# A change to a kernel

A Trainium2 kernel in raw Bass. Each change is traced through the code before it is run; then its result is given, and at the end why.

## The inputs

From the reference program:

~~~python
kernel_name = 'mk_flamingo_gated_d2_seqx_r8_46d15c'
~~~

The reference program's inputs, by name, type and shape:

~~~text
x: float32 [2, 256, 128]
ctx_1024: float32 [2, 512, 128]
mask_1x1xSxS2_bk0: bool [1, 1, 256, 512]
mask_BxSxS2_bk1: bool [2, 256, 512]
g_xattn: float32 [2]
g_ffn: float32 [2]
L0_xattn_Wq: float32 [128, 128]
L0_xattn_bq: float32 [128]
L0_xattn_Wk: float32 [128, 128]
L0_xattn_bk: float32 [128]
L0_xattn_Wv: float32 [128, 128]
L0_xattn_bv: float32 [128]
L0_xattn_Wo: float32 [128, 128]
L0_xattn_bo: float32 [128]
L0_ffn_weight: float32 [128, 128]
L1_xattn_W_Q: float32 [1024, 128]
L1_xattn_b_Q: float32 [1024]
L1_xattn_W_K: float32 [1024, 128]
L1_xattn_b_K: float32 [1024]
L1_xattn_W_V: float32 [1024, 128]
L1_xattn_b_V: float32 [1024]
L1_xattn_W_out: float32 [128, 1024]
L1_xattn_b_out: float32 [128]
L1_ffn_Wg: float32 [128, 32]
L1_ffn_W1: float32 [32, 128, 64]
L1_ffn_W2: float32 [32, 64, 128]
L1_ffn_W3: float32 [32, 128, 64]
L1_ffn_Ws1: float32 [128, 128]
L1_ffn_Ws2: float32 [128, 128]
L1_ffn_Ws3: float32 [128, 128]
~~~

## The kernel

This version passes the check below. Parts that the changes do not touch are left out, as marked.

~~~python
import concourse.bass as bass
from concourse import mybir
from contextlib import ExitStack
F32 = mybir.dt.float32
F32R = mybir.dt.float32r
BF16 = mybir.dt.bfloat16
U8 = mybir.dt.uint8
ALU = mybir.AluOpType
ACT = mybir.ActivationFunctionType
X = mybir.AxisListType.X
P = 128
B, SQ, SK = 2, 256, 512
TOK = B * SQ
NT = TOK // P
NC = B * SK // P
NQ = SQ // P
NK = SK // P
LN_EPS = 1e-5
COL, NCOLS = {}, 0
for _name, _n in (("bq0", 1), ("bk0", 1), ("bq00", 1), ("bk00", 1), ("bq1", 8), ("bk1", 8), ("gates", 4), ("lo_k", 1), ("lo_q", 1),
                  ("neg_half", 4), ("bv0", 1), ("bv1", 8)):
    COL[_name], NCOLS = slice(NCOLS, NCOLS + _n), NCOLS + _n
FAR = 1.7e38
EXPERTS, HID, TOP = 32, 64, 4
CAP = 4 * TOK * TOP // EXPERTS
PAIRS = EXPERTS // 2
HALVES = PAIRS + 1
LEAD = 6
NS, NP, NCOL = 3, 6, 8
NV = 4
NV1 = 3
NKQ = 3
class Block:
    def __init__(self, m, layer, b, g, first):
        self.m, self.layer, self.b, self.g, self.first = m, layer, b, g, first
        self.heads, self.width, self.depth = ((4, 32, 8), (2, 64, 64))[layer]
        self.groups = (4, 8)[layer]
        self.units = self.heads * NQ
        self.end = first + self.units
        last = layer == 1 and b == B - 1 and g == self.groups - 1
        self.mix_at = self.end + (1 if last else (2, 3)[layer])
        late = layer == 1 and b == B - 1 and g >= self.groups - 2
        self.copy_at = self.mix_at + (2 if layer == 1 and not late else 1)
        self.out_at = self.copy_at + (0 if last else 1)
def make_blocks():
    blocks, first = [], 0
    for layer in range(2):
        for b in range(B):
            for g in range((4, 8)[layer]):
                blocks.append(Block(len(blocks), layer, b, g, first))
                first = blocks[-1].end
    return blocks
BLOCKS = make_blocks()
TOTAL = BLOCKS[-1].end
EXPERTS_AT = TOTAL - 1
QUADS = PAIRS // 2
STEPS = QUADS + 1
LN01_AT = 6
L1_AT = BLOCKS[8].first
Y_DONE = {(k.layer, k.b): k.out_at + 1 for k in BLOCKS if k.g == k.groups - 1}
LATE_JOBS = {"ln": 7, "logits": 8, "rank": 11, "turn_gate": 14}
LATE_ROUTER = {3: (0, 1), 5: (3,), 9: (6, 10), 11: (11, 12)}
HIDDEN_AT = {e: (e,) for e in range(2 * STEPS)}
HIDDEN_AT.update({STEPS: (), STEPS + 1: (STEPS, STEPS + 1)})
JOB_BANKS = 4
TWO_BANKS_AT = 60
def make_plan():
    before = [("k", 0), ("ln", 0, 0), ("kn", 0), ("q", 0), ("qn", 0)]
    plan = {1: [("v0", 0)]}
    for k in BLOCKS[8:]:
        plan.setdefault(k.first - (14 if k.m == 9 else 12 if k.m == 10 else 13 if k.g or k.b else 15), []).append(("k", k.m))
        plan.setdefault(k.first - (12 if k.m == 8 else 11), []).append(("q", k.m))
    for n, name in enumerate(("kn", "qn", "v0")):
        plan.setdefault(LN01_AT + (7, 9, 15)[n], []).append((name, 1))
    for two in range(8):
        for half in range(2):
            plan.setdefault(BLOCKS[8 + 2 * two].first - 4 + 4 * half, []).append(("v1", two, half))
# ... lines 78 to 82 left out
        for o, job in ((1, ("turn_x", b)), (3, ("rotate", b)), (7, ("turn_xq", b)), (9, ("ffn", b)),
                       (14, ("ln", 2, b))):
            plan.setdefault(Y_DONE[0, b] + o, []).append(job)
    after = {}
# ... lines 87 to 110 left out
    after = {o: tuple(js) for o, js in after.items()}
    return before, plan, after, number, place, highs
BEFORE, PLAN, AFTER, NUMBER, PLACE, HIGHS = make_plan()
SECOND_BANK = next(j for j in PLACE if PLACE[j] == (1, 1))
MORE_ON_ACT = (36, 40, 42, 46, 48, 68, 70, 78, 80, 102, 110, 112)
GATE_SLOTS = 4
RING = 3
LAG = 3
WEIGHTS_AT = dict(zip((88, 90, 92, 94, 96, 98, 106, 107, 109, 110, 112, 113, 115, 116, 118, 119, 122, 123, 124, 125, 126, 127), range(22)))
WEIGHTS_LATER = {0: (22,), 1: (23, 24), 2: (25, 26)}
def on_act(u):
    return u % 2 == 1 or u in MORE_ON_ACT
SPLIT_AT = dict(zip((23, 33, 42, 49, 54, 58, 62, 66, 70, 74, 77, 80),
                    [("ctx", 0), ("ctx", 1)] + [("w1", g) for g in range(8)] + [("ctx", 2), ("ctx", 3)]))
EXPERT_PIECES = (slice(0, 6), slice(6, 12), slice(12, HALVES))
PIECES_FROM = 14
MASKS_AT = (16, 26, 35, 41)
VALUES_AT = {4: (0, (0, 1, 2, 3)), 28: (1, (0, 1)), 37: (1, (2, 3))}
def mixes(k):
    return k.b + 1 if k.layer == 0 else k.m - 5
def turns_of_stack0(m):
    return m // 4 + (1 if m % 4 else 0)
def turns_of_stack(m):
    return (m - 8) // NKQ + 1
def turn_home(u):
    return u % 3 if u < L1_AT else u % 2
def score_home(u):
    return u % 3 if u < L1_AT else (u + 1) % 2
def maxed_before(u):
    return max((v + 1 for v in range(u) if score_home(v) == score_home(u)), default=0)
def copies_before(i, u):
    return (u - i + 2) // 3
def unit(u):
    k = [k for k in BLOCKS if k.first <= u < k.end][0]
    return (k, *divmod(u - k.first, NQ))
def build(nc, a, out):
    ctx = ExitStack()
    with ctx:
        def sb(name, shape, dt=F32):
            return ctx.enter_context(nc.sbuf_tensor(name, shape, dt))
        def sem(name):
            return ctx.enter_context(nc.semaphore(name))
        bank = [ctx.enter_context(nc.psum_tensor(f"bank{i}", [P, 512], F32)) for i in range(8)]
# ... lines 154 to 158 left out
        u_bank, v_bank, moe_bank = (bank[0], bank[2]), (bank[1], bank[3], bank[5]), (bank[4], bank[7])
        ident = sb("ident", [P, P])
# ... lines 161 to 167 left out
        tanh_g = sb("tanh_g", [P, 4])
        warm = sb("warm", [P, 1])
        x_sb = sb("x_sb", [P, NT, P])
# ... lines 171 to 178 left out
        tmp = sb("tmp", [P, NQ, P])
# ... lines 180 to 246 left out
        def w1_part(n, g):
            return (w1_early if g < 4 else w1_late)[:, g % 4, n, :, :]
        def w1_values(n, g):
            return (w1_early if g < 4 else w1_late)[:, g % 4:g % 4 + 2, n, 2, :]
# ... lines 251 to 256 left out
        yT = tmp[:, :, :].rearrange("p t c -> p (t c)")
# ... lines 258 to 262 left out
        def expert_step(low, which, d):
            if d < QUADS:
                return homes[3 * d + which][:, 256 * low:256 * low + 256]
            c = 256 * (which % 2) + 128 * low
            return homes[3 * d + which // 2][:, c:c + 128]
        def expert_part(low, which, p):
            d, i = divmod(p, 2)
            return expert_step(low, which, d)[:, i * P:(i + 1) * P]
# ... lines 271 to 309 left out
        y_used = sem("y_used")
# ... lines 311 to 315 left out
        late_sc_ready = sem("late_sc_ready")
        sel_ready = sem("sel_ready")
        wgt_ready = sem("wgt_ready")
        gate_staged = sem("gate_staged")
        gate_loaded = [sem(f"gate_loaded{i}") for i in range(GATE_SLOTS)]
        u_ready = sem("u_ready")
        v_ready = sem("v_ready")
        silu_ready = sem("silu_ready")
        prod_ready = sem("prod_ready")
        hid_ready = sem("hid_ready")
        high_hid_ready = sem("high_hid_ready")
        low_hid_ready = sem("low_hid_ready")
        last_low_ready = sem("last_low_ready")
        weights_split = sem("weights_split")
        yT_ready = sem("yT_ready")
        y_turned = sem("y_turned")
        down_done = sem("down_done")
        stored = sem("stored")
        BY_DVE, BY_POOL = ((0, 0), (3, 1)), ((0, 1), (2, 0), (2, 1), (3, 0))
        LN = {(0, 0): 0, (0, 1): 1, (1, 0): 2, (2, 0): 3, (1, 1): 4, (2, 1): 5, (3, 0): 6, (3, 1): 7}
        def ln_tiles(n, b):
            return range(NQ * b, NQ * b + NQ)
        def normed_rows(n, b):
            return (xn_ready, NQ * (BY_DVE.index((n, b)) + 1)) if (n, b) in BY_DVE else (xn_by_pool, NQ * (BY_POOL.index((n, b)) + 1))
        def gated(e):
            return e + 1 - (e + 1) // STEPS
        def jobs_done(groups):
            return 1 + max(n for j, n in NUMBER.items() if (j[0] in ("k", "q") and j[1] - 16 in groups)
                           or (j[0] == "v1" and 2 * j[1] - 8 in groups))
        def freed(job):
            return job_free[PLACE[job][0]], PLACE[job][1] + 1
        staged_k = nc.dram_tensor("staged_k", (B, P, 2, SK), F32R, kind="Internal").ap()
        staged_gate = nc.dram_tensor("staged_gate", (B, PAIRS, 2, SQ), F32, kind="Internal").ap()
        staged_q = nc.dram_tensor("staged_q", (B, P, 4, SQ), F32R, kind="Internal").ap()
        block = ctx.enter_context(nc.Block())
        @block.sync
        def _(sp):
            sp.dma_start(x_sb[:, 0:NQ, :], a["x"][:, 0:NQ, :]).then_inc(ld["x0"], 16)
            sp.dma_start(ctxT[:, 0:SK], a["ctxT"][:, 0:SK]).then_inc(ld["ctx0"], 16)
            sp.dma_start(w0T[:, 0:2, :], a["w0T"][:, 0:2, :]).then_inc(ld["w0"], 16)
            sp.dma_start(fw[:, :], a["L0_ffn_weight"]).then_inc(ld["fw"], 16)
            sp.dma_start(m0_u8[:, :, :], a["mask0"]).then_inc(ld["m0"], 16)
            sp.dma_start(w0T[:, 2:4, :], a["w0T"][:, 2:4, :]).then_inc(ld["w0v"], 16)
            sp.dma_start(x_sb[:, NQ:NT, :], a["x"][:, NQ:NT, :]).then_inc(ld["x1"], 16)
            sp.dma_start(ctxT[:, SK:2 * SK], a["ctxT"][:, SK:2 * SK]).then_inc(ld["ctx1"], 16)
            sp.dma_start(bo0[:, :], a["L0_xattn_bo"].partition_broadcast(P)).then_inc(ld["bo0"], 16)
            sp.dma_start(had[:, :], a["hadamard"]).then_inc(ld["had"], 16)
            def stage_k0(b):
                sp.wait_ge(*freed(("kn", b)))
                for low, src in ((0, k1_high[:, b, :]), (1, k1_low[:, b, :])):
                    sp.dma_start(staged_k[b, :, low, :].bitcast(F32), src.bitcast(F32)).then_inc(k_staged[b], 16)
            def stage_q0(b):
                sp.wait_ge(*freed(("qn", b)))
                for low in range(2):
                    sp.dma_start(staged_q[b, :, low::2, :].bitcast(F32),
                                 q1_split[:, b, low, :].bitcast(F32).unsqueeze(1).to_broadcast([P, 2, SQ])).then_inc(q_staged[b], 16)
            def stack_k0(k):
                i, c = k.m % 4, 32 * k.g
                sp.wait_ge(k_staged[k.b], 32)
                if k.m >= 4:
                    sp.wait_ge(scored, BLOCKS[k.m - 4].end)
                sp.dma_start(k0[:, i, :].bitcast(F32),
                             staged_k[k.b, c:c + 32, :, :].bitcast(F32).rearrange("c j k -> (c j) k").unsqueeze(1)
                             .to_broadcast([64, 2, SK])).then_inc(stacked0[i], 16)
            def stack_q0(k):
                i, c = k.m % 4, 32 * k.g
                sp.wait_ge(q_staged[k.b], 32)
                if k.m >= 4:
                    sp.wait_ge(scored, BLOCKS[k.m - 4].end)
                for h in range(4):
                    sp.dma_start(q0[32 * h:32 * h + 32, i, h, :].bitcast(F32),
                                 staged_q[k.b, c + 8 * h:c + 8 * h + 8, :, :].bitcast(F32)
                                 .rearrange("c j q -> (c j) q")).then_inc(stacked0[i], 16)
# ... lines 389 to 405 left out
            def stack_k(k):
                i, s = k.m % 2, k.m % NKQ
                sp.wait_ge(*freed(("k", k.m)))
                sp.wait_ge(scored, BLOCKS[k.m - NKQ].end)
                for h in range(2):
                    sp.dma_start(k1_both[own[h], s, h, :].bitcast(F32), k1_low[own[h], i, :].bitcast(F32)).then_inc(k_stacked[s][h], 16)
                    sp.dma_start(k1_both[own[1 - h], s, h, :].bitcast(F32), k1_high[own[h], s, :].bitcast(F32)).then_inc(k_stacked[s][h], 16)
            def stack_q(k):
                i, s = k.m % 2, k.m % NKQ
                sp.wait_ge(high_ready, HIGHS["q", k.m])
                sp.wait_ge(scored, BLOCKS[k.m - NKQ].end)
                for h in range(2):
                    sp.dma_start(q1[own[h], s, h, :, :].bitcast(F32),
                                 q1_split[own[h], i, 0, :].bitcast(F32).unsqueeze(1).to_broadcast([64, 2, SQ])).then_inc(q_stacked[s][h], 16)
                    if h == 0:
                        sp.wait_ge(*freed(("q", k.m)))
                    sp.dma_start(q1_both[own[1 - h], s, h, :].bitcast(F32),
                                 q1_split[own[h], i, 1, :].bitcast(F32)).then_inc(q_stacked[s][h], 16)
# ... lines 424 to 429 left out
                            w, name, part = (we1, we3, we2)[n % 3], ("we1", "we3", "we2")[n % 3], EXPERT_PIECES[n // 3]
                            sp.wait_ge(job_done, NUMBER["out", B - 1] + 1)
                            sp.wait_ge(ctx_split, 2 * B)
                            sp.wait_ge(w1_split, 8)
                            sp.wait_ge(mask_ready[1], B * NQ)
                            sp.dma_start(w[:, part, :], a[name][:, part, :]).then_inc(ld[f"moe{n // 3}"], 16)
            def load_gates(b, d):
                n = b * QUADS + d
                if n >= GATE_SLOTS:
                    b_old, d_old = divmod(n - GATE_SLOTS, QUADS)
                    sp.wait_ge(hid_ready, b_old * STEPS + d_old + 1)
                for h in range(2):
                    sp.dma_start(gate_rows[n % GATE_SLOTS][own[h], :].rearrange("p (i t) -> p i t", i=2),
                                 staged_gate[b, 2 * d:2 * d + 2, h, :].partition_broadcast(HID)).then_inc(gate_loaded[n % GATE_SLOTS], 16)
            def store(b):
                sp.wait_ge(y_used, 3 + b)
                sp.dma_start(out.rearrange("b (t p) d -> p b t d", p=P)[:, b, :, :],
                             x_sb[:, NQ * b:NQ * b + NQ, :]).then_inc(stored, 16)
            sp.wait_ge(job_done, jobs_done(range(8)))
            for b in range(B):
                sp.wait_ge(*freed(("turn_gate", b)))
                sp.dma_start(staged_gate[b].rearrange("p h t -> (p h) t"), gateT[b]).then_inc(gate_staged, 16)
                sp.wait_ge(gate_staged, 16 * (b + 1))
                for d in range(QUADS):
                    load_gates(b, d)
            for b in range(B):
                store(b)
            sp.wait_ge(stored, 16 * B)
        @block.gpsimd
        def _(pool):
            late = [0]
            def publish_late(ins):
                late[0] += 1
                ins.then_inc(late_ready, 1)
                pool.wait_ge(late_ready, late[0])
            def power_of(n, b):
                pool.wait_ge(var_ready, LN[n, b] + 1)
                ts = ln_tiles(n, b)
                cols = slice(ts[0], ts[-1] + 1)
                pool.tensor_tensor(rstd[:, cols], veps[:, cols], neg_half[:, cols], ALU.pow).then_inc(rstd_ready, 1)
            def rows_of(n, b):
                if (n, b) in BY_POOL:
                    pool.wait_ge(rstd_ready, LN[n, b] + 1)
                    for i in ln_tiles(n, b):
                        pool.tensor_scalar(xn[:, i, :], x_sb[:, i, :], mv[:, i, 0:1], rstd[:, i:i + 1],
                                           ALU.subtract, ALU.mult).then_inc(xn_by_pool, 1)
            def rstd_of(n, b):
                power_of(n, b)
                rows_of(n, b)
            def norm(u):
                pool.wait_ge(recipped, u + 1)
                p = probs[:, u % NP, :]
                pool.tensor_scalar(p, p, rsum[:, u % NCOL:u % NCOL + 1], 1.0, ALU.mult, ALU.mult).then_inc(normed, 1)
            splits = [0]
            def split(high, low, full, ready):
                splits[0] += 1
                pool.tensor_scalar(high, full, 1.0, 1.0, ALU.mult, ALU.mult).then_inc(split_step, 1)
                pool.wait_ge(split_step, splits[0])
                pool.tensor_tensor(low, full, high.bitcast(F32), ALU.subtract).then_inc(ready, 1)
            def split_part(what, n):
                if what == "ctx":
                    if n % 2 == 0:
                        pool.wait_ge(ld[f"ctx{n // 2}"], 16)
                    c = slice(n * SQ, (n + 1) * SQ)
                    split(ctx_high[:, c], ctx_low[:, c], ctxT[:, c], ctx_split)
                else:
                    pool.wait_ge(ld["w1"], 16)
                    if n == 4:
                        pool.wait_ge(scored, TOTAL // 2)
                    split(w1_part(0, n), w1_part(1, n), w1_full[:, n, :, :], w1_split)
# ... lines 500 to 514 left out
            def low_hid(e):
                if e >= 2 * STEPS - 2:
                    return
                cols = 2 * SQ if e % STEPS < QUADS else SQ
                pool.wait_ge(high_hid_ready, e + 1)
                if e >= RING:
                    pool.wait_ge(down_done, e + 1 - RING)
                pool.tensor_tensor(hid_low[:, e % RING, 0:cols], hidT[:, e % RING, 0:cols], hid_high[:, e % RING, 0:cols].bitcast(F32),
                                   ALU.subtract).then_inc(low_hid_ready, 1)
# ... lines 524 to 530 left out
            pool.wait_ge(ld["m0"], 16)
            pool.tensor_scalar(mask0[:, :, :], m0_u8[:, :, :], FAR, -FAR, ALU.mult, ALU.add).then_inc(mask_ready[0], 1)
            publish_late(pool.memset(q0[:, 2:4, :, :].bitcast(F32), 0.0))
            publish_late(pool.memset(val[:, 1:NV, :, :], 0.0))
            def values(b, g):
                if b:
                    pool.wait_ge(mixed, g + 1)
                pool.wait_ge(*freed(("v0", b)))
                cols_of = [x[:, :, :].rearrange("p k (h j c) -> p k h j c", h=4, j=4)[:, :, :, g, :] for x in (val[:, g, :, :], v_flat)]
                pool.tensor_scalar(cols_of[0], cols_of[1], 1.0, 1.0, ALU.mult, ALU.mult).then_inc(val_ready, 1)
            def scale_bias(layer):
                pool.wait_ge(tanh_ready, 1)
                pool.wait_ge(*((ld["bo1"], 32) if layer else (ld["bo0"], 16)))
                bo = (bo0, bo1)[layer]
                pool.tensor_scalar(bo[:, :], bo[:, :], tanh_g[:, layer:layer + 1], 1.0, ALU.mult, ALU.mult).then_inc(bias_scaled, 1)
            def add_bias(layer, b):
                pool.wait_ge(bias_scaled, layer + 1)
                pool.wait_ge(*normed_rows(2 * layer, b))
                x = x_sb[:, NQ * b:NQ * b + NQ, :]
                pool.tensor_tensor(x, x, (bo0, bo1)[layer][:, :].unsqueeze(1).to_broadcast([P, NQ, P]), ALU.add).then_inc(biased, 1)
            for t in range(-LEAD, TOTAL):
                for b in range(B):
# ... lines 553 to 600 left out
        def _(act):
# ... lines 602 to 604 left out
            def exp(u):
                act.wait_ge(maxed, u + 1)
                if u >= NP:
                    act.wait_ge(turned, u - NP + 1)
                if u >= NCOL:
                    act.wait_ge(recipped, u - NCOL + 1)
                c = u % NCOL
                act.activation(probs[:, u % NP, :], masked[:, u % NS, :], ACT.Exp, scale=-1.0,
                               bias=neg_max[:, c:c + 1], accum_out=sums[:, c:c + 1]).then_inc(exped, 1)
            def copy_turned(u):
                k, h, qt = unit(u)
                act.wait_ge(turned, u + 1)
                if k.m >= 2:
                    act.wait_ge(mixed, k.m - 1)
                i = turn_home(u)
                act.activation(probsT[:, k.m % 2, h, :, qt * P:qt * P + P],
                               (turn_bank if k.layer else turn_bank0)[i][:, :].rearrange("p (k q) -> p k q", q=P),
                               ACT.Copy).then_inc((copied if k.layer else copied0)[i], 1)
            def mix_copy(k):
                n = mixes(k)
                act.wait_ge(mixed, k.m + 1)
                if n in (3, 4):
                    act.wait_ge(job_done, NUMBER["out", n - 3] + 1)
                elif n > 4:
                    act.wait_ge(projected_out, n - 4)
                bias = bv1[:, k.g:k.g + 1] if k.layer else bv0[:, 0:1]
                act.activation(mixT[:, n % 2, :], mix_bank[:, 0:SQ], ACT.Identity, bias=bias).then_inc(mix_copied, 1)
            def job(j):
                name, n = j[0], NUMBER[j]
                if name in ("v0", "v1", "ffn", "rank", "rotate", "out") or j == ("ln", 0, 0):
# ... lines 635 to 663 left out
                elif name == "ln":
                    ts = ln_tiles(*j[1:])
                    c = slice(ts[0] * P, (ts[-1] + 1) * P)
                    if j[1] == 2:
                        act.activation(x1_high[:, c], job_bank[:, 0:SQ], ACT.Copy).then_inc(x1_high_ready, 1)
                    elif j[1] == 3:
                        act.activation(xnT[:, 0, c], job_bank[:, 0:SQ], ACT.Copy).then_inc(half_done, 1)
                        act.activation(x1_high[:, c], job_bank[:, 0:SQ], ACT.Copy).then_inc(x1_high_ready, 1)
                    else:
                        act.activation(xnT[:, j[1] % 3, c], job_bank[:, 0:SQ], ACT.Copy).then_inc(free, 1)
                elif name == "turn_x":
                    act.activation(xnT[:, 1, j[1] * SQ:(j[1] + 1) * SQ], job_bank[:, 0:SQ], ACT.Copy).then_inc(free, 1)
                elif name == "turn_fw":
                    act.activation(fwT[:, :], job_bank[:, 0:P], ACT.Copy).then_inc(free, 1)
                elif name == "turn_xq":
                    act.activation(xqT[:, :], job_bank[:, 0:SQ], ACT.Copy).then_inc(free, 1)
                elif name == "logits":
                    if j[1]:
# ... lines 682 to 693 left out
                elif name == "turn_gate":
                    act.activation(gateT[j[1]], job_bank[0:EXPERTS, 0:SQ], ACT.Copy).then_inc(free, 1)
            act.wait_ge(warm_ready, 1)
            act.activation(warm[:, :], warm[:, :], ACT.Exp)
            act.wait_ge(ld["cols"], 16)
            for j in BEFORE:
                job(j)
            act.activation(tanh_g[:, :], gates[:, :], ACT.Tanh).then_inc(tanh_ready, 1)
            def attend(t):
                for k in BLOCKS:
                    if t == k.copy_at and (k.layer or k.g == 3):
                        mix_copy(k)
                for j in PLAN.get(t - 1, ()):
                    job(j)
                if 0 <= t + LEAD - 2 < TOTAL:
                    exp(t + LEAD - 2)
                if 0 <= t - 1 < TOTAL and on_act(t - 1):
                    copy_turned(t - 1)
            for t in range(-LEAD, EXPERTS_AT):
                attend(t)
                if t == EXPERTS_AT - 1:
                    act.activation(warm[:, :], warm[:, :], ACT.Silu)
            def high_hid(e):
                cols = 2 * SQ if e % STEPS < QUADS else SQ
                act.wait_ge(hid_ready, e + 1)
                if e >= RING:
                    act.wait_ge(down_done, e + 1 - RING)
                act.activation(hid_high[:, e % RING, 0:cols], hidT[:, e % RING, 0:cols], ACT.Copy).then_inc(high_hid_ready, 1)
            def copy_y(b):
                act.wait_ge(down_done, (b + 1) * STEPS)
                if b:
                    act.wait_ge(y_turned, b)
                act.activation(yT, moe_bank[b][:, 0:SQ], ACT.Copy).then_inc(yT_ready, 1)
            for b in range(B):
                for p in range(HALVES):
                    e, n = b * STEPS + p // 2, b * HALVES + p
                    if b == 0 and p % 2 == 0:
                        attend(EXPERTS_AT + p)
                        attend(EXPERTS_AT + p + 1)
                    if p % 2 == 0:
                        wide = 2 * SQ if p < PAIRS else SQ
                        act.wait_ge(u_ready, e + 1)
                        if e >= 2:
                            act.wait_ge(hid_ready, e - 1)
                        act.activation(silu[:, e % 2, 0:wide], u_bank[e % 2][:, 0:wide], ACT.Silu).then_inc(silu_ready, 1)
                        if n + 1 == LATE_JOBS["ln"]:
                            job(("ln", 3, 1))
                        if n == LATE_JOBS["logits"] + 2:
                            job(("logits", 1))
                        if n == LATE_JOBS["turn_gate"] - 2:
                            job(("turn_gate", 1))
                        for done in HIDDEN_AT.get(e - 1, ()):
                            high_hid(done)
                    if n == HALVES + 7:
                        copy_y(0)
            high_hid(2 * STEPS - 1)
            copy_y(1)
        @block.vector
        def _(dve):
            steps = [0]
            def step(ins):
                steps[0] += 1
                ins.then_inc(dve_step, 1)
                dve.wait_ge(dve_step, steps[0])
            def steps_of(instructions):
                for ins in instructions:
                    steps[0] += 1
                    ins.then_inc(dve_step, 1)
                dve.wait_ge(dve_step, steps[0])
            def ln_stats(n, b):
                ts = ln_tiles(n, b)
                steps_of([dve.bn_stats(stats[:, t, :], x_sb[:, t, :]) for t in ts])
                steps_of([dve.bn_aggr(mv[:, t, :], stats[:, t, :]) for t in ts])
                cols = slice(ts[0], ts[-1] + 1)
                dve.tensor_scalar(veps[:, cols], mv[:, cols, 1], LN_EPS, None, ALU.add).then_inc(var_ready, 1)
            def ln_norm(n, b):
                dve.wait_ge(rstd_ready, LN[n, b] + 1)
                for t in ln_tiles(n, b):
                    dve.tensor_scalar(xn[:, t, :], x_sb[:, t, :], mv[:, t, 0:1], rstd[:, t:t + 1],
                                      ALU.subtract, ALU.mult).then_inc(xn_ready, 1)
            def add_y(layer, b, gate):
                x = x_sb[:, NQ * b:NQ * b + NQ, :]
                y = (job_banks[PLACE["out", b][0]][:, 0:SQ] if layer == 0 else moe_bank[0][:, 0:SQ] if layer == 2
                     else y_bank[:, b * SQ:b * SQ + SQ]).rearrange("p (t c) -> p t c", c=P)
                used, n = freed(("out", b)) if layer == 0 else (y_used, 2 * layer + b - 1)
                if layer < 2:
                    dve.wait_ge(biased, (1, 2, 3, 4)[2 * layer + b])
                dve.scalar_tensor_tensor(out=x, in0=y, scalar=tanh_g[:, gate:gate + 1], in1=x,
                                         op0=ALU.mult, op1=ALU.add).then_inc(used, 1)
                dve.wait_ge(used, n)
            def mask_max(u):
                k, h, qt = unit(u)
                dve.wait_ge(scored, u + 1)
                if u >= NS:
                    dve.wait_ge(exped, u - NS + 1)
                mask = mask0[:, qt, :] if k.layer == 0 else mask1[:, k.b, qt, :]
                c = u % NCOL
                dve.tensor_tensor_reduce(out=masked[:, u % NS, :], in0=score_bank[score_home(u)][:, :], in1=mask,
                                         scale=-float(k.depth) ** -0.5, scalar=3.0e38, op0=ALU.add, op1=ALU.min,
                                         accum_out=neg_max[:, c:c + 1]).then_inc(maxed, 1)
            def recip(u):
                c = u % NCOL
                dve.wait_ge(exped, u + 1)
                if u >= NCOL:
                    dve.wait_ge(normed, u - NCOL + 1)
                dve.reciprocal(rsum[:, c:c + 1], sums[:, c:c + 1]).then_inc(recipped, 1)
            def copy_turned(u):
                k, h, qt = unit(u)
                dve.wait_ge(turned, u + 1)
                if k.m >= 2:
                    dve.wait_ge(mixed, k.m - 1)
                i = turn_home(u)
                dve.tensor_copy(probsT[:, k.m % 2, h, :, qt * P:qt * P + P],
                                (turn_bank if k.layer else turn_bank0)[i][:, :]
                                .rearrange("p (k q) -> p k q", q=P)).then_inc((copied if k.layer else copied0)[i], 1)
            def job(j):
                name, n = j[0], NUMBER[j]
                job_bank, free = job_banks[PLACE[j][0]], job_free[PLACE[j][0]]
                if name == "v0":
                    dve.wait_ge(job_done, n + 1)
                    if j[1]:
                        dve.wait_ge(val_ready, 4)
                    dve.tensor_copy(v_flat, job_bank[:, :].rearrange("p (k c) -> p k c", k=NK)).then_inc(free, 1)
                elif name in ("kn", "qn"):
                    dve.wait_ge(high_ready, HIGHS[j])
                    if name == "kn":
                        low, bank_in, bias, high = k1_low[:, j[1], :], job_bank[:, :], bk0, k1_high[:, j[1], :]
                    else:
                        low, bank_in, bias, high = q1_split[:, j[1], 1, :], job_bank[:, 0:SQ], bq0, q1_split[:, j[1], 0, :]
                    dve.scalar_tensor_tensor(out=low, in0=bank_in, scalar=bias[:, 0:1], in1=high.bitcast(F32),
                                             op0=ALU.add, op1=ALU.subtract).then_inc(free, 1)
                elif name == "v1":
                    two, half = j[1:]
                    dve.wait_ge(job_done, n + 1)
                    if two >= 1:
                        dve.wait_ge(mixed, 8 if two < NV1 else 8 + 2 * (two - NV1 + 1))
                    dve.tensor_copy(val1[:, two % NV1, 2 * half:2 * half + 2, :],
                                    job_bank[:, :].rearrange("p (k c) -> p k c", k=2)).then_inc(free, 1)
                elif name == "ln" and j[1] >= 2:
                    dve.wait_ge(x1_high_ready, 2 * (j[1] - 2) + j[2] + 1)
                    c = slice(j[2] * SQ, (j[2] + 1) * SQ)
                    dve.tensor_tensor(x1_low[:, c], job_bank[:, 0:SQ], x1_high[:, c].bitcast(F32), ALU.subtract).then_inc(free, 1)
                elif name in ("k", "q"):
                    k = BLOCKS[j[1]]
                    i, row = k.m % 2, slice(k.g, k.g + 1)
                    if k.layer == 0:
                        dve.wait_ge(high_ready, HIGHS[j])
                        if name == "k":
                            dve.scalar_tensor_tensor(out=k0[:, 0, :], in0=job_bank[:, :], scalar=bk00[:, 0:1], in1=high_k.bitcast(F32),
                                                     op0=ALU.add, op1=ALU.add).then_inc(free, 1)
                            return
                        return
                    dve.wait_ge(high_ready, HIGHS[j])
                    if name == "k":
                        if k.m < 10:
                            dve.wait_ge(k_staged[k.m - 8], 32)
                        else:
                            for h in range(2):
                                dve.wait_ge(k_stacked[(k.m - 2) % NKQ][h], 32 * turns_of_stack(k.m - 2))
                        low, bank_in, bias, high = k1_low[:, i, :], job_bank[:, :], bk1, k1_high[:, k.m % NKQ, :]
                    else:
                        if k.m < 10:
                            dve.wait_ge(q_staged[k.m - 8], 32)
                        else:
                            for h in range(2):
                                dve.wait_ge(q_stacked[(k.m - 2) % NKQ][h], 32 * turns_of_stack(k.m - 2))
                        low, bank_in, bias, high = q1_split[:, i, 1, :], job_bank[:, 0:SQ], bq1, q1_split[:, i, 0, :]
                    dve.scalar_tensor_tensor(out=low, in0=bank_in, scalar=bias[:, row], in1=high.bitcast(F32),
                                             op0=ALU.add, op1=ALU.subtract).then_inc(free, 1)
            def first_rows():
                j = ("ln", 0, 0)
                dve.wait_ge(job_done, NUMBER[j] + 1)
                dve.tensor_copy(xnT[:, 0, 0:SQ], job_banks[PLACE[j][0]][:, 0:SQ]).then_inc(job_free[PLACE[j][0]], 1)
            def query0(h):
                i, r = PLACE["q", 0][0], slice(32 * h, 32 * h + 32)
                ins = dve.scalar_tensor_tensor(out=q0[r, 0, h, :], in0=job_banks[i][r, 0:SQ], scalar=bq00[r, 0:1],
                                               in1=high_q[r, :].bitcast(F32), op0=ALU.add, op1=ALU.add)
                ins.then_inc(q0_ready if h < 3 else job_free[i], 1)
# ... lines 872 to 957 left out
            def router(b, o):
# ... lines 959 to 990 left out
                if o == (12 if b else 14):
# ... lines 992 to 996 left out
                    dve.scalar_tensor_tensor(out=kept[:, :, :], in0=rank, scalar=float(CAP),
                                             in1=sel_b[:, NQ * b:NQ * b + NQ, :],
                                             op0=ALU.is_lt, op1=ALU.mult).then_inc(free, 1)
                    dve.wait_ge(*freed(("rank", b)))
                    if b:
                        dve.wait_ge(late_sc_ready, 1)
# ... lines 1003 to 1044 left out
            def multiply(e):
                if e % STEPS == QUADS:
                    return
                v = v_bank[e % 3][:, :]
                dve.wait_ge(silu_ready, e + 1)
                dve.wait_ge(v_ready, e + 1)
                dve.tensor_tensor(v, v, silu[:, e % 2, :], ALU.mult).then_inc(prod_ready, 1)
# ... lines 1052 to 1064 left out
            for b in range(B):
                for p in range(HALVES):
# ... lines 1067 to 1073 left out
                        multiply(e)
                        for done in HIDDEN_AT[e]:
                            hidden(done)
                    if b == 0:
                        t = EXPERTS_AT + p
                        if 0 <= t - 1 < TOTAL and not on_act(t - 1):
                            copy_turned(t - 1)
                    if n == HALVES + 9:
                        dve.wait_ge(y_turned, 1)
                        add_y(2, 0, 3)
            for e, cols in ((2 * STEPS - 2, 2 * SQ), (2 * STEPS - 1, SQ)):
                dve.wait_ge(high_hid_ready, e + 1)
                dve.wait_ge(down_done, e + 1 - RING)
                dve.tensor_tensor(hid_low[:, e % RING, 0:cols], hidT[:, e % RING, 0:cols], hid_high[:, e % RING, 0:cols].bitcast(F32),
                                  ALU.subtract).then_inc(last_low_ready, 1)
            dve.wait_ge(y_turned, 2)
            add_y(2, 1, 3)
        @block.tensor
        def _(pe):
            def turn_tiles(dst, tiles, rows=P):
                for t, src in enumerate(tiles):
                    ins = pe.transpose(dst[0:rows, t * P:t * P + P], src, ident[:, :])
                return ins
            def three(dst, high, low, moving_high, moving_low):
                pe.matmul(dst, high, moving_high, start=True, stop=False)
                pe.matmul(dst, high, moving_low, start=False, stop=False)
                return pe.matmul(dst, low, moving_high, start=False, stop=True)
            def job(j):
                name, (i, before) = j[0], PLACE[j]
                job_bank = job_banks[i]
                if before:
                    pe.wait_ge(job_free[i], before)
                if j == SECOND_BANK:
                    pe.wait_ge(maxed, L1_AT - 1)
                if name in ("k", "q"):
                    k = BLOCKS[j[1]]
                    if k.layer == 1:
                        pe.wait_ge(w1_split, k.g + 1)
                        high, low = (w1_part(n, k.g)[:, 0 if name == "q" else 1, :] for n in range(2))
                        if name == "q":
# ... lines 1114 to 1116 left out
                            pe.matmul(job_bank[:, 0:SQ], high, x1_high[:, c], start=False, stop=False)
                            pe.wait_ge(*freed(("ln", 2, k.b)))
                            ins = pe.matmul(job_bank[:, 0:SQ], high, x1_low[:, c], start=False, stop=True)
                        else:
# ... lines 1121 to 1126 left out
                    if name == "q":
                        pe.wait_ge(*freed(("ln", 0, 0)))
                        ins = pe.matmul(job_bank[:, 0:SQ], w00T[:, 0, :], xnT[:, 0, 0:SQ], start=True, stop=True)
                    else:
# ... lines 1131 to 1136 left out
                elif name == "qn":
                    pe.wait_ge(*freed(("ln", 0, j[1])))
                    ins = pe.matmul(job_bank[:, 0:SQ], w0T[:, 0, :], xnT[:, 0, j[1] * SQ:j[1] * SQ + SQ], start=True, stop=True)
                elif name == "v0":
# ... lines 1141 to 1161 left out
                elif name == "turn_x":
                    pe.wait_ge(*freed(("out", j[1])))
                    ins = turn_tiles(job_bank, [x_sb[:, t, :] for t in ln_tiles(1, j[1])])
                elif name == "rotate":
                    pe.wait_ge(ld["had"], 16)
                    pe.wait_ge(*freed(("turn_x", j[1])))
                    b = j[1]
                    for t in range(NQ):
# ... lines 1170 to 1177 left out
                elif name == "ffn":
                    pe.wait_ge(*freed(("turn_fw",)))
                    pe.wait_ge(*freed(("turn_xq", j[1])))
                    for t in range(NQ):
                        ins = pe.matmul(job_bank[:, t * P:t * P + P], xqT[:, t * P:t * P + P], fwT[:, :], start=True, stop=True)
                elif name == "logits":
                    pe.wait_ge(ld["wg"], 16)
                    pe.wait_ge(half_done, 2 * j[1] + 1)
                    if j[1]:
                        pe.wait_ge(y_used, 2)
                    for t in range(NQ):
                        c = j[1] * SQ + t * P
# ... lines 1190 to 1228 left out
            def turn(u):
                pe.wait_ge(normed, u + 1)
                i = turn_home(u)
                if u < L1_AT:
                    if u >= 3:
                        pe.wait_ge(copied0[i], u // 3)
                elif u < L1_AT + 2:
                    pe.wait_ge(copied0[i], copies_before(i, L1_AT))
                else:
                    pe.wait_ge(copied[i], (u - L1_AT) // 2)
                turn_tiles((turn_bank0 if u < L1_AT else turn_bank)[i], [probs[:, u % NP, n * P:n * P + P] for n in range(NK)]).then_inc(turned, 1)
            def mix(k):
# ... lines 1241 to 1250 left out
                else:
                    two, odd = divmod(k.m - 8, 2)
                    for half in range(2):
                        pe.wait_ge(*freed(("v1", two, half)))
                    v = val1[:, two % NV1, :, odd * P:odd * P + P]
                    first = last = True
# ... lines 1257 to 1264 left out
            def project_out(k):
                n = mixes(k)
                pe.wait_ge(mix_copied, n)
                if k.g == 0:
                    pe.wait_ge(ld["bo1"], 32)
                    if k.b:
                        pe.wait_ge(y_used, 1)
                    else:
                        pe.wait_ge(copied0[2], copies_before(2, L1_AT))
# ... lines 1274 to 1279 left out
            def keep_busy(n):
                for _ in range(n):
                    pe.matmul(mix_bank[:, 0:SQ], val[:, 0, 0, :], val[:, 0, 0:2, :], start=True, stop=True)
            pe.wait_ge(late_ready, 1)
            keep_busy(4)
            for j in BEFORE:
                if j[0] == "ln":
                    pe.wait_ge(ld["ident"], 16)
                job(j)
                keep_busy({"q": 1, "qn": 1}.get(j[0], 0))
# ... lines 1290 to 1311 left out
            def up(e, which, out, ready):
                b, d = divmod(e, STEPS)
                c = slice(b * SQ, b * SQ + SQ)
                if b == 0:
                    pe.wait_ge(weights_split, 3 * d + which + 1)
                if which == 0 and e >= 2:
                    pe.wait_ge(silu_ready, e - 1)
                if which == 1 and e >= 3:
                    pe.wait_ge(hid_ready, e - 2)
                for i, p in enumerate(range(2 * d, min(2 * d + 2, HALVES))):
                    ins = three(out[e % len(out)][:, i * SQ:(i + 1) * SQ], expert_part(0, which, p), expert_part(1, which, p),
                                x1_high[:, c], x1_low[:, c])
                ins.then_inc(ready, 1)
            def down(e, part):
                b, d = divmod(e, STEPS)
                if part != "low":
                    if e == 0:
                        pe.wait_ge(mix_copied, mixes(BLOCKS[-1]))
                    if d == 0 and b:
                        pe.wait_ge(wgt_ready, 2)
                    if b == 0:
                        pe.wait_ge(weights_split, 3 * d + 3)
                    pe.wait_ge(high_hid_ready, e + 1)
                if part != "high":
                    pe.wait_ge(*((low_hid_ready, e + 1) if e < 2 * STEPS - 2 else (last_low_ready, e + 3 - 2 * STEPS)))
                y = moe_bank[b][:, 0:SQ]
                for i, p in enumerate(range(2 * d, min(2 * d + 2, HALVES))):
                    high, low = (hid[:, e % RING, i * SQ:(i + 1) * SQ] for hid in (hid_high, hid_low))
                    w_high, w_low = expert_part(0, 2, p), expert_part(1, 2, p)
                    if part != "low":
                        pe.matmul(y, w_high, high, start=(p == 0), stop=False, skip_group_check=True)
                        pe.matmul(y, w_low, high, start=False, stop=False, skip_group_check=True)
                    if part != "high":
                        ins = pe.matmul(y, w_high, low, start=False, stop=(p == PAIRS), skip_group_check=True)
                if part != "high":
                    ins.then_inc(down_done, 1)
            def turn_y(b):
                pe.wait_ge(yT_ready, b + 1)
                if b:
                    pe.wait_ge(y_used, 3)
                turn_tiles(moe_bank[0], [tmp[:, t, :] for t in range(NQ)]).then_inc(y_turned, 1)
            for b in range(B):
                for p in range(HALVES):
                    e, n = b * STEPS + p // 2, b * HALVES + p
                    if b == 0:
                        attend(EXPERTS_AT + p)
                    if n == 0:
                        pe.wait_ge(maxed, TOTAL)
                        pe.wait_ge(*freed(("ln", 3, 0)))
                    if n == 2:
                        pe.wait_ge(copied[0], (TOTAL - L1_AT) // 2)
                    if n == 3:
                        pe.wait_ge(copied[1], (TOTAL - L1_AT) // 2)
                    if p % 2 == 0:
                        up(e, 0, u_bank, u_ready)
                    if n == HALVES:
                        down(QUADS - LAG, "both")
                    if p % 2 or p == PAIRS:
                        up(e, 1, v_bank, v_ready)
                        for done in HIDDEN_AT.get(e - LAG, ()):
                            if done != QUADS - LAG:
                                down(done, "both")
                    if n == HALVES + 9:
                        turn_y(0)
                    for j in AFTER.get(n, ()):
                        if j == ("ln", 3, 1):
                            pe.wait_ge(*freed(("logits", 0)))
                        job(j)
            for e in range(2 * STEPS - LAG, 2 * STEPS - 2):
                down(e, "both")
            for part in ("high", "low"):
                for e in range(2 * STEPS - 2, 2 * STEPS):
                    down(e, part)
            turn_y(1)
def lay_out(inputs, np):
    f = {n: np.asarray(v) for n, v in inputs.items()}
    new = {}
    new["x"] = f["x"].reshape(NT, P, P).transpose(1, 0, 2)
    new["ctxT"] = f["ctx_1024"].reshape(B * SK, P).T
    new["mask0"] = f["mask_1x1xSxS2_bk0"].reshape(NQ, P, SK).transpose(1, 0, 2)
    new["mask1"] = f["mask_BxSxS2_bk1"].reshape(B, NQ, P, SK).transpose(2, 0, 1, 3)
    w00T = np.empty((P, 2, P), np.float32)
    for i, n in enumerate(("L0_xattn_Wq", "L0_xattn_Wk")):
# ... lines 1395 to 1434 left out
def kernel(**inputs):
# ... lines 1436 to 1441 left out
    def give(name, array):
        arrays[f"in_{name}"] = array
        args[name] = nc.dram_tensor(f"in_{name}", array.shape, _mybir.dt.from_np(array.dtype), kind="ExternalInput").ap()
    for name, array in lay_out(inputs, _np).items():
        give(name, _np.ascontiguousarray(array))
    out = nc.dram_tensor("out_0", (2, 256, 128), _mybir.dt.float32, kind="ExternalOutput").ap()
# ... lines 1448 to 1451 left out
~~~

## The check

Each version is built for the chip and then run in the instruction-level simulator with its race detector on. The run must end, and the outputs must be finite and agree with the reference within bounds. A version can fail by a data race, a semaphore race, a deadlock, NaN or inf, wrong values, a read of memory that it has not written, or a refusal by the build. The simulator fills memory that was never written with NaN and refuses most reads of bytes that still belong to an earlier tile.

## Change 1, to the kernel above

~~~diff
--- before.py
+++ after.py
@@ -58,8 +58,8 @@
 LN01_AT = 6
 L1_AT = BLOCKS[8].first
 Y_DONE = {(k.layer, k.b): k.out_at + 1 for k in BLOCKS if k.g == k.groups - 1}
-LATE_JOBS = {"ln": 7, "logits": 8, "rank": 11, "turn_gate": 14}
-LATE_ROUTER = {3: (0, 1), 5: (3,), 9: (6, 10), 11: (11, 12)}
+LATE_JOBS = {"ln": 8, "logits": 9, "rank": 11, "turn_gate": 14}
+LATE_ROUTER = {3: (0, 1), 5: (3,), 10: (6, 10), 11: (11, 12)}
 HIDDEN_AT = {e: (e,) for e in range(2 * STEPS)}
 HIDDEN_AT.update({STEPS: (), STEPS + 1: (STEPS, STEPS + 1)})
 JOB_BANKS = 4
@@ -328,6 +328,7 @@
         last_low_ready = sem("last_low_ready")
         weights_split = sem("weights_split")
         yT_ready = sem("yT_ready")
+        second_yT_ready = sem("second_yT_ready")
         y_turned = sem("y_turned")
         down_done = sem("down_done")
         stored = sem("stored")
@@ -442,9 +443,14 @@
                     sp.dma_start(gate_rows[n % GATE_SLOTS][own[h], :].rearrange("p (i t) -> p i t", i=2),
                                  staged_gate[b, 2 * d:2 * d + 2, h, :].partition_broadcast(HID)).then_inc(gate_loaded[n % GATE_SLOTS], 16)
             def store(b):
-                sp.wait_ge(y_used, 3 + b)
-                sp.dma_start(out.rearrange("b (t p) d -> p b t d", p=P)[:, b, :, :],
-                             x_sb[:, NQ * b:NQ * b + NQ, :]).then_inc(stored, 16)
+                if b == 0:
+                    sp.wait_ge(y_used, 3)
+                    sp.dma_start(out.rearrange("b (t p) d -> p b t d", p=P)[:, b, :, :],
+                                 x_sb[:, NQ * b:NQ * b + NQ, :]).then_inc(stored, 16)
+                else:
+                    for t in range(NQ):
+                        sp.wait_ge(y_used, 4 + t)
+                        sp.dma_start(out[b, t * P:t * P + P, :], x_sb[:, NQ * b + t, :]).then_inc(stored, 16)
             sp.wait_ge(job_done, jobs_done(range(8)))
             for b in range(B):
                 sp.wait_ge(*freed(("turn_gate", b)))
@@ -723,7 +729,10 @@
                 act.wait_ge(down_done, (b + 1) * STEPS)
                 if b:
                     act.wait_ge(y_turned, b)
-                act.activation(yT, moe_bank[b][:, 0:SQ], ACT.Copy).then_inc(yT_ready, 1)
+                if b == 0:
+                    act.activation(yT, moe_bank[b][:, 0:SQ], ACT.Copy).then_inc(yT_ready, 1)
+                else:
+                    act.activation(yT[:, 0:P], moe_bank[b][:, 0:P], ACT.Copy).then_inc(yT_ready, 1)
             for b in range(B):
                 for p in range(HALVES):
                     e, n = b * STEPS + p // 2, b * HALVES + p
@@ -736,9 +745,9 @@
                         if e >= 2:
                             act.wait_ge(hid_ready, e - 1)
                         act.activation(silu[:, e % 2, 0:wide], u_bank[e % 2][:, 0:wide], ACT.Silu).then_inc(silu_ready, 1)
-                        if n + 1 == LATE_JOBS["ln"]:
+                        if n == LATE_JOBS["ln"]:
                             job(("ln", 3, 1))
-                        if n == LATE_JOBS["logits"] + 2:
+                        if n == LATE_JOBS["logits"] + 1:
                             job(("logits", 1))
                         if n == LATE_JOBS["turn_gate"] - 2:
                             job(("turn_gate", 1))
@@ -1086,8 +1095,13 @@
                 dve.wait_ge(down_done, e + 1 - RING)
                 dve.tensor_tensor(hid_low[:, e % RING, 0:cols], hidT[:, e % RING, 0:cols], hid_high[:, e % RING, 0:cols].bitcast(F32),
                                   ALU.subtract).then_inc(last_low_ready, 1)
-            dve.wait_ge(y_turned, 2)
-            add_y(2, 1, 3)
+            dve.wait_ge(down_done, 2 * STEPS)
+            dve.tensor_copy(yT[:, P:SQ], moe_bank[1][:, P:SQ]).then_inc(second_yT_ready, 1)
+            for t in range(NQ):
+                x = x_sb[:, NQ + t, :]
+                dve.wait_ge(y_turned, 2 + t)
+                dve.scalar_tensor_tensor(out=x, in0=moe_bank[0][:, t * P:t * P + P], scalar=tanh_g[:, 3:4], in1=x,
+                                         op0=ALU.mult, op1=ALU.add).then_inc(y_used, 1)
         @block.tensor
         def _(pe):
             def turn_tiles(dst, tiles, rows=P):
@@ -1349,7 +1363,13 @@
                 pe.wait_ge(yT_ready, b + 1)
                 if b:
                     pe.wait_ge(y_used, 3)
-                turn_tiles(moe_bank[0], [tmp[:, t, :] for t in range(NQ)]).then_inc(y_turned, 1)
+                if b == 0:
+                    turn_tiles(moe_bank[0], [tmp[:, t, :] for t in range(NQ)]).then_inc(y_turned, 1)
+                else:
+                    for t in range(NQ):
+                        if t:
+                            pe.wait_ge(second_yT_ready, 1)
+                        pe.transpose(moe_bank[0][:, t * P:t * P + P], tmp[:, t, :], ident[:, :]).then_inc(y_turned, 1)
             for b in range(B):
                 for p in range(HALVES):
                     e, n = b * STEPS + p // 2, b * HALVES + p
@@ -1366,6 +1386,9 @@
                         up(e, 0, u_bank, u_ready)
                     if n == HALVES:
                         down(QUADS - LAG, "both")
+                    if n == LATE_JOBS["ln"]:
+                        pe.wait_ge(*freed(("logits", 0)))
+                        job(("ln", 3, 1))
                     if p % 2 or p == PAIRS:
                         up(e, 1, v_bank, v_ready)
                         for done in HIDDEN_AT.get(e - LAG, ()):
@@ -1374,9 +1397,8 @@
                     if n == HALVES + 9:
                         turn_y(0)
                     for j in AFTER.get(n, ()):
-                        if j == ("ln", 3, 1):
-                            pe.wait_ge(*freed(("logits", 0)))
-                        job(j)
+                        if j != ("ln", 3, 1):
+                            job(j)
             for e in range(2 * STEPS - LAG, 2 * STEPS - 2):
                 down(e, "both")
             for part in ("high", "low"):
~~~

### Trace

1. The diff in order.
- `LATE_JOBS` "ln" 7→8 and "logits" 8→9; `LATE_ROUTER` key 9→10.
- New semaphore `second_yT_ready`.
- `store(1)` becomes two DMAs, one per 128-row tile, on `y_used` 4 and 5, each adding 16 to `stored`.
- `copy_y(1)` on ScalarE copies only columns 0:128 of `moe_bank[1]` (bank 7).
- The ACT conditions for the late ln and logits jobs shift.
- The VectorE tail copies columns 128:256 of bank 7, then adds per tile from `moe_bank[0]` (bank 4).
- `turn_y(1)` increments `y_turned` per transpose.
- PE runs `("ln", 3, 1)` at n == 8, before the v matmuls, and skips it in `AFTER`.

2. Late ln. HALVES = 17, so n = 8 has b = 0, p = 8, e = 4. PE issues `up(4, 0, ...)`, then waits on `freed(("logits", 0))`, then runs the job; p is even and not 16, so no v matmul follows at n = 8. ACT at n = 8 waits `u_ready` 5, which `up(4, 0)` supplies earlier in PE order, applies Silu and takes the ln job. No cycle shows in these lines. The removed wait on logits 0 reappears before the moved job.

3. Late logits. PE waits `half_done, 2 * j[1] + 1` = 3, given by ACT's ln job at n = 8. ACT takes logits at `LATE_JOBS["logits"] + 1` = 10, the same n as the old 8 + 2. The contents of `AFTER`, the router body and the VectorE call of these jobs are left out, so the chosen banks and the router shift are unseen; nothing printed contradicts them.

4. Can the tail deadlock? STEPS = 9, so both copies wait `down_done` 18. ACT also waits `y_turned` 1. The VectorE copy needs only `down_done` and raises `second_yT_ready`. PE tile 0 needs `yT_ready` 2 and `y_used` 3; tile 1 needs `second_yT_ready` 1. VectorE then needs `y_turned` 2 and 3, and PE supplies 1 + 2 = 3 in total. Every wait has a source that does not wait on it.

5. Do the `tmp` bytes race? `yT` is a view of `tmp`. The VectorE write to columns 128:256 could overwrite bytes that `turn_y(0)` reads, but VectorE has already passed `dve.wait_ge(y_turned, 1)` at n == HALVES + 9. ACT writes columns 0:128 after `y_turned` 1. The two writes are disjoint, and each transpose waits on its own writer.

6. Operands of the new instructions: VectorE reads fp32 PSUM and writes fp32 SBUF; the add takes one PSUM tensor, one SBUF tensor and a [P, 1] scalar, within the one-PSUM-input limit. `out[b, t * P:t * P + P, :]` and `x_sb[:, NQ * b + t, :]` are both 128 × 128. These are legal.

7. `y_used` by hand: two layer-1 adds reach 2, `add_y(2, 0, 3)` reaches 3, the tail tiles reach 4 and 5. All of these are VectorE increments, and that queue is FIFO. Store waits of 3, 4 and 5 name the right tiles.

8. Is bank 7 shared at one time? ACT reads `moe_bank[1][:, 0:P]`, VectorE reads `moe_bank[1][:, P:SQ]`, both released by `down_done` 18. No line orders them. The Trainium skill's PSUM text says two engines on one bank and quadrant collide even for reads at disjoint columns. This is a real hardware hazard; whether the simulator's detector counts two reads is not stated.

9. Bank 4 has the same shape: after tile 0, VectorE reads `moe_bank[0][:, 0:P]`, while PE tile 1 may write `moe_bank[0][:, P:SQ]`, held only by `second_yT_ready`, which was raised before the add. The bytes are disjoint, the bank is the same, and nothing orders the pair. In the kernel above `turn_tiles(...)` incremented `y_turned` after both tiles, so the add followed both. `project_out` waits `y_used` 1 before the second half of `y_bank`, which suggests bank-level ordering is kept elsewhere. This is a second candidate, for a data race.

10. What does the end of SP wait for? The diff leaves `sp.wait_ge(stored, 16 * B)` unchanged, with B = 2: threshold 32. Before the change, two DMAs gave exactly 32. Now `store(0)` gives 16, tile 0 gives 16 and tile 1 gives 16, total 48. Between the two tile DMAs SP waits only on `y_used` 5, never on `stored`.

11. Can different increments satisfy 32? Take `stored` = 16 after `store(0)`. With both tile DMAs in flight, 32 can come from all of tile 0, all of tile 1, or a part of each. The Trainium skill's DMA text says engines finish independently, and that when two DMAs in flight share a semaphore a threshold can pass before the earlier one has landed. The last store is also not covered: SP can leave with 16 increments outstanding. No other printed wait on `stored` exists, so nothing closes this.

12. Does the kernel above already share a semaphore this loosely? `k_staged` and `bo1` wait for 32; `gate_staged` waits 16·(b+1) before the next DMA is issued. Those printed waits need their full totals, and the old `stored` wait did too, so the new one stands out.

13. Ranking. The under-counted `stored` wait follows from arithmetic alone and fits the definition of a semaphore race on every schedule. The bank 7 and bank 4 overlaps come earlier in time, but rest on whether the detector orders disjoint columns by bank, and for bank 7 on whether it counts two reads. The forecast is a semaphore race on `stored`, with a PSUM bank conflict the main alternative.

Verdict before the run: it fails with a semaphore race (chance of passing: 9 in 100).

### Result

The version failed with a data race.

~~~text
PsumBankConflict: PSUM bank conflict (core 0): Activation READ(bank7) and the earlier DVE READ(bank7) both use PSUM bank 7, partitions 0-31, and nothing orders them: the earlier instruction is DVE instruction #652 and engine Activation is only synchronized with DVE instructions through #651.
Prior Instruction I-3541 : DVE TensorCopy wait:S[down_done]>=18 out=[dt.float32@tmp_set+128:[[256, 128], [1, 128]]] in=[dt.float32@bank7_set+128:[[512, 128], [1, 128]]]  update:S[second_yT_ready]++1
Current Instruction I-2094 : ACT Activation wait:S[y_turned]>=1 out=[dt.float32@tmp_set:[[256, 128], [1, 128]]] in=[dt.float32@bank7_set:[[512, 128], [1, 128]], 0, 1, 0] func=ActivationFunctionType.Copy  update:S[yT_ready]++1
~~~

## Trying a fix

Step 8 found it: I-2094 reads `bank7` on Activation beside I-3541, DVE #652, while Activation is synchronized only through #651. A wait on `yT_ready` 2 before the VectorE copy orders them. Step 9's shared bank 4 and step 10's 32 of 48 need mending too.

~~~diff
--- before.py
+++ after.py
@@ -461,5 +461,5 @@
             for b in range(B):
                 store(b)
-            sp.wait_ge(stored, 16 * B)
+            sp.wait_ge(stored, 16 * (B + NQ - 1))
         @block.gpsimd
         def _(pool):
@@ -1097,9 +1097,10 @@
                                   ALU.subtract).then_inc(last_low_ready, 1)
             dve.wait_ge(down_done, 2 * STEPS)
+            dve.wait_ge(yT_ready, 2)
             dve.tensor_copy(yT[:, P:SQ], moe_bank[1][:, P:SQ]).then_inc(second_yT_ready, 1)
             for t in range(NQ):
                 x = x_sb[:, NQ + t, :]
                 dve.wait_ge(y_turned, 2 + t)
-                dve.scalar_tensor_tensor(out=x, in0=moe_bank[0][:, t * P:t * P + P], scalar=tanh_g[:, 3:4], in1=x,
+                dve.scalar_tensor_tensor(out=x, in0=moe_bank[t][:, t * P:t * P + P], scalar=tanh_g[:, 3:4], in1=x,
                                          op0=ALU.mult, op1=ALU.add).then_inc(y_used, 1)
         @block.tensor
@@ -1370,5 +1371,5 @@
                         if t:
                             pe.wait_ge(second_yT_ready, 1)
-                        pe.transpose(moe_bank[0][:, t * P:t * P + P], tmp[:, t, :], ident[:, :]).then_inc(y_turned, 1)
+                        pe.transpose(moe_bank[t][:, t * P:t * P + P], tmp[:, t, :], ident[:, :]).then_inc(y_turned, 1)
             for b in range(B):
                 for p in range(HALVES):
~~~

VectorE now reads bank 7 only after ScalarE's copy. Tile 1 is transposed into bank 7 after `yT_ready` 2 and `second_yT_ready` 1, so both readers are done and VectorE's tile 0 add has bank 4 alone. `stored` must reach 48, its full total. The new wait closes no cycle, since ScalarE needs only `down_done` 18 and `y_turned` 1. The left-out router lines remain the main risk. Chance of passing: 88 in 100.

The patched version passed the check.

The run confirms that the patched version, with its three mends together, meets the check; it was not run on a chip. The patch cures the fault: VectorE's read of bank 7 now follows ScalarE's. It gives up the overlap of the two copies, but keeps the per-tile tail. The wait on `down_done` 18 before the VectorE copy is now implied by `yT_ready` 2. No run tested the bank 4 and `stored` hunks alone.

## Why change 1 failed

The rule that decides the case stands in the Trainium skill's PSUM text: two engines that use one bank and quadrant at the same time collide, reads against reads and disjoint columns included. Both reads wait for `down_done` 18, which puts neither before the other.

Before the change, ScalarE copied both tiles of `moe_bank[1]` in one instruction, so no second engine read that bank at the tail.

On a chip, overlapping copies would raise `PSUM_COLLISION` and mostly return wrong data; one release makes overlap likely. That chip run is not run.

The trace in hindsight. Step 8 found the reported pair, and step 13 then ranked it below `stored`, so the verdict named a semaphore race where the result is a data race. Step 8 said "whether the simulator's detector counts two reads is not stated", which is true of the check's text, yet the rule that it cited includes reads. Both copies run on every schedule and stay unordered, and step 13's own "come earlier in time" already pointed to the banks.

Steps 10 and 11 count correctly: 48 increments against a wait of 32. The increments left out of that wait are ordered neither after it nor after those it counts, so it is a race by the rule for such waits. The run stopped earlier and did not show it. The patched version waits for 48, the full total.

Step 9's bank 4 pair is also real in the printed order, and no run showed it. The patched version turns tile 1 into bank 7, after both copies have read that bank. The old `turn_tiles(...)` incremented `y_turned` only after both tiles, which protected bank 4.

To carry over. When two of TensorE, ScalarE and VectorE use one PSUM bank and quadrant, check that waits order the two accesses, even when both are reads or their columns are disjoint. Rank such a pair by when it is met, ahead of faults at the kernel's end.
